# A change to a kernel

A Trainium2 kernel in raw Bass. Each change is traced through the code before it is run; then its result is given, and at the end why.

## The inputs

The reference program's inputs, by name, type and shape:

~~~text
x: float32 [16, 128, 256]
ctx_2048: float32 [16, 128, 256]
g_xattn: float32 [2]
g_ffn: float32 [2]
L0_xattn_time_decay: float32 [256]
L0_xattn_time_first: float32 [256]
L0_ffn_W_q: float32 [256, 128]
L0_ffn_keys: float32 [2, 64, 64]
L0_ffn_down_embed: float32 [512, 256]
L0_ffn_up_embed: float32 [512, 256]
L0_ffn_gate_w: float32 [256, 1024]
L0_ffn_up_w: float32 [256, 1024]
L0_ffn_down_w: float32 [1024, 256]
L1_xattn_Wq: float32 [256, 256]
L1_xattn_Wg: float32 [256, 256]
L1_xattn_bg: float32 [256]
L1_xattn_Wkv: float32 [512, 256]
L1_xattn_Wo: float32 [256, 256]
L1_ffn_expert_bias: float32 [8]
L1_ffn_gate_w: float32 [8, 256]
L1_ffn_w1: float32 [8, 128, 256]
L1_ffn_w2: float32 [8, 256, 128]
L1_ffn_w3: float32 [8, 128, 256]
L1_ffn_sw1: float32 [128, 256]
L1_ffn_sw2: float32 [256, 128]
L1_ffn_sw3: float32 [128, 256]
~~~

## The kernel

This version passes the check below. Parts that the changes do not touch are left out, as marked.

~~~python
from contextlib import ExitStack
import concourse.bass as bass
from concourse import mybir
ALU = mybir.AluOpType
ACT = mybir.ActivationFunctionType
F32 = mybir.dt.float32
F32R = mybir.dt.float32r
BF16 = mybir.dt.bfloat16
U32 = mybir.dt.uint32
AX_X = mybir.AxisListType.X
P = 128
NSEQ = 16
D = 256
C = D // P
GT = 4
GN = GT * P
NG = NSEQ // GT
NK = 64
TOPK = 8
NEXP = 512
EC = NEXP // P
HEADS = 16
HD = D // HEADS
HC = HEADS // C
KVW = P + HC
IC = 1024 // P
NE = 8
LN_EPS = 1e-5
Z_EPS = 1e-6
U_MOST = 60.0
LOWEST = -3.0e38
BANKS = 6
FIRST_MAINS = 3
GROUPS = [range(FIRST_MAINS), range(FIRST_MAINS, NG)]
TILES = NG * GT
def most_blocks(tiles):
    return (2 * P * tiles + NE * (P - 1)) // P
GROUP_BLOCKS = [most_blocks(len(mains) * GT) for mains in GROUPS]
GROUP_PAIRS = [(n + 1) // 2 for n in GROUP_BLOCKS]
PAIRS = sum(GROUP_PAIRS)
SENDS = 8
RESULTS = 6
ROW = D + 1
OUT_ROWS = 2 * P * TILES
LATER = KVW + TOPK * TOPK + C + (2 + C) * NE + TOPK + C * P + 4 * NK + NE * GT + GT + max(GROUP_BLOCKS) + P + 2 * TILES
PAD = P + 1
MAIN_FIRST = [0, 4, 8, 12]
WKV_FIRST = [0, 8, 4, 12]
MLP_UNITS = IC + EC
LAG = 3
RING = LAG + 1
UP = 2 * D
PEER_UP = D
UPS = IC * UP + EC * PEER_UP
def block_cols(w):
    return PEER_UP if w >= IC else UP
def block_at(w):
    return min(w, IC) * UP + max(w - IC, 0) * PEER_UP
def group_of(main):
    return 0 if main < FIRST_MAINS else 1
def pair_of(n):
    return (0, n) if n < GROUP_PAIRS[0] else (1, n - GROUP_PAIRS[0])
def pair_blocks(n):
    grp, i = pair_of(n)
    return min(2, GROUP_BLOCKS[grp] - 2 * i)
def steps(text):
    out = []
    for item in text.split(","):
        kind, g, *which = item.split()
        out += [(kind, int(g), int(part)) for part in which]
    return out
START = """wkv_in 0 0, setup 0 0, wkv_in 0 1, wkv_in 1 0, wkv_in 0 2, kv_k 0 0, kv_e 0 0, wkv_out 0 0, wkv_in 1 1, kv_k 0 1,
    wkv_out 0 1, wkv_in 1 2, wkv_out 0 2, kv_e 0 1, kv_v 0 0, kv_c 0 0, wkv_out 0 3 4, kv_k 0 2, kv_e 0 2, wkv_in 1 3,
    wkv_out 0 5, kv_v 0 1, kv_c 0 1, wkv_in 1 4, split 0 0, kv_k 0 3, kv_e 0 3, kv_v 0 2, kv_c 0 2, wkv_out 1 0,
    wkv_out 0 6 7, kv_k 1 0, kv_e 1 0, kv_v 0 3, kv_c 0 3, x_stats 0 0, split 0 1, wkv_out 1 1, kv_k 1 1, kv_e 1 1, kv_v 1 0,
    kv_c 1 0, mlp_in 0 0 1, mlp_in 0 2, kv_v 1 1, kv_k 1 2, wq 0 0, wkv_out 1 2, kv_c 1 1, kv_e 1 2, wkv_out 1 3 4"""
PLAN = {
    ("mlp", 0): {
        1: "wkv_out 1 5, casts 0 0, query 0 0",
        2: "wkv_out 1 6 7, x_stats 1 0, kv_v 1 2, kv_c 1 2, query 0 1",
        3: "route_in 2 1, route_in 2 2, query 2 0, wkv_in 2 0",
        4: "query 2 1, wkv_in 2 1, route 0 2 3, wkv_in 2 2 3 4",
        5: "route 0 4 5 6",
        6: "route 0 7 8, wkv_out 2 0",
        7: "wkv_out 2 1",
        8: "peer_in 0 0, wkv_out 2 2 3",
        9: "wkv_out 2 4 5",
        10: "wkv_out 2 6 7, x_stats 2 0, kv_k 1 3, kv_e 1 3",
        11: "mlp_in 1 0, kv_v 1 3, kv_c 1 3, kv_m 0 0 1 2 3",
        12: "mlp_in 1 1, route 1 2, kv_m 1 0 1 2 3",
        13: "mlp 0 14 15, mlp_in 1 2, route 1 3",
    },
    ("mlp", 1): {
        1: "mlp_out 0 0, route 1 4, kv_k 2 0, kv_e 2 0",
        2: "route 1 5, kv_k 2 1, kv_v 2 0, kv_c 2 0, kv_e 2 1",
        3: "route 1 6, wkv_in 3 0, kv_k 2 2, kv_v 2 1, kv_c 2 1, kv_e 2 2",
        4: "route 1 7, wkv_in 3 1, kv_k 2 3, kv_v 2 2, kv_c 2 2, kv_e 2 3",
        5: "wkv_in 3 2 3 4, route 1 8, kv_v 2 3, kv_c 2 3",
        6: "wkv_out 3 0 1",
        7: "wkv_out 3 2 3",
        8: "peer_in 1 0, wkv_out 3 4 5, query 1 0",
        9: "kv_k 3 0, kv_e 3 0, query 1 1",
        10: "wkv_out 3 6 7, x_stats 3 0, kv_k 3 1, kv_v 3 0, kv_c 3 0, kv_e 3 1, kv_m 2 0 1 2 3",
        11: "kv_k 3 2, kv_v 3 1, kv_c 3 1, kv_e 3 2, mlp_in 2 0",
        12: "kv_k 3 3, kv_v 3 2, kv_c 3 2, kv_e 3 3, clear 0 0, mlp_in 2 1",
        13: "mlp_in 2 2, kv_v 3 3, kv_c 3 3, kv_m 3 0 1 2 3, route_in 3 1, mlp 1 14 15, route_in 3 2, qg 0 0 1",
    },
# ... lines 108 to 138 left out
LAST = """mlp_out 3 0, attn_in 3 0, shared 0 0 1, shared 1 0, shared 2 0, attn_in 3 1, shared 1 1, shared 2 1,
# ... lines 140 to 144 left out
SCHED = steps(START)
for f in range(NG):
    for part in range(1, MLP_UNITS + 2):
# ... lines 148 to 152 left out
        if part in PLAN[("mlp", f)]:
            SCHED += steps(PLAN[("mlp", f)][part])
SCHED += steps(LAST)
APPLY = {"wkv_in": 1, "route_in": 1, "attn_in": 1, "moe_in": 1, "mlp_in": 0}
TRANSPOSE = {kind: part + 1 for kind, part in APPLY.items()}
OPEN_GROUPS = (0, 1)
DEN_SCALE = {(0, 0): 0, (0, 1): 1, (1, 0): 0, (1, 1): 2}
NORM_ACT = {("wkv_in", 1), ("mlp_in", 0)}
XN_ORDER = {s[:2]: n for n, s in enumerate(s for s in SCHED if APPLY.get(s[0]) == s[2])}
SPLIT_ORDER = {s: n for n, s in enumerate(s for s in XN_ORDER if s[0] == "mlp_in")}
STATS = ("wkv_in", "x_stats", "attn_in", "moe_in")
STATS_ORDER = {s[:2]: n for n, s in enumerate(s for s in SCHED if s[0] in STATS and s[2] == 0)}
XN_COUNT = {s: sum(1 for r, m in XN_ORDER.items() if m <= n and (r in NORM_ACT) == (s in NORM_ACT))
            for s, n in XN_ORDER.items()}
ALL_UNITS = [("mlp", f, u) for f in range(NG) for u in range(MLP_UNITS)]
QUERY_ORDER = [s[1] for s in SCHED if s[0] == "query" and s[2] == 0]
OWN_ROWS = (0, 1)
ROUTE_TURN = {s[1]: n for n, s in enumerate(s for s in SCHED if s[0] == "route" and s[2] == 2)}
HID_TURN = {s: n + 1 for n, s in enumerate(s for s in ALL_UNITS if s[2] >= IC)}
def wkv_seqs(g):
    return [WKV_FIRST[g] + t for t in range(GT)]
def main_seqs(f):
    return [MAIN_FIRST[f] + t for t in range(GT)]
def build(nc, io):
    with ExitStack() as ctx:
        def sb(name, shape, dt=F32):
            return ctx.enter_context(nc.sbuf_tensor(name, shape, dt))
        def sem(name):
            return ctx.enter_context(nc.semaphore(name))
        ring = [ctx.enter_context(nc.psum_tensor(f"ring{k}", [P, GN], F32)) for k in range(BANKS)]
        acc = [ctx.enter_context(nc.psum_tensor(f"acc{k}", [P, 2, D], F32)) for k in range(2)]
# ... lines 184 to 189 left out
        gates = small[:, P + 2 * C:]
# ... lines 191 to 193 left out
        def const(width):
            at[0] += width
            return later[:, at[0] - width:at[0]]
# ... lines 197 to 212 left out
        with nc.sbuf_tensor("ax_l", [P, C, GN], F32R) as ax_l:
            pass
        decay = sb("decay", [P, C, GT * PAD])
        ew = sb("ew", [P, C])
        bias_a = sb("bias_a", [P, C])
        own_weight = sb("own_weight", [P, C])
        minus_half = sb("minus_half", [P, GT])
        with nc.sbuf_tensor("qg_h", [P, C, UP], F32R) as qg_h:
# ... lines 221 to 225 left out
        with nc.sbuf_tensor("qg_l", [P, C, UP], F32R) as qg_l:
# ... lines 227 to 267 left out
        with nc.sbuf_tensor("ax_h", [P, C, GN], F32R) as ax_h:
# ... lines 269 to 313 left out
        with nc.sbuf_tensor("up_h", [P, UPS], F32R) as up_h:
# ... lines 315 to 317 left out
        x_rows = [nc.dram_tensor(f"x_rows{grp}", (n * P, ROW), F32, kind="Internal").ap()
                  for grp, n in enumerate(GROUP_BLOCKS)]
        y_rows = nc.dram_tensor("y_rows", (OUT_ROWS, D), F32, kind="Internal").ap()
# ... lines 321 to 355 left out
        act_setup = sem("act_setup")
        var_ready = sem("var_ready")
        rstd_ready = sem("rstd_ready")
        xn_ready = sem("xn_ready")
        xn_scaled = sem("xn_scaled")
        rstd_made = sem("rstd_made")
        high_ready = sem("high_ready")
        ev_ready = sem("ev_ready")
        first_values = sem("first_values")
        scanned = sem("scanned")
        own_scaled = sem("own_scaled")
        past_added = sem("past_added")
        recip_ready = sem("recip_ready")
        den_scaled = sem("den_scaled")
        den_ready = sem("den_ready")
        y_ready = sem("y_ready")
        k_ready = sem("k_ready")
        k_negative = sem("k_negative")
        k_parts = sem("k_parts")
        kv_masked = sem("kv_masked")
        diff_ready = sem("diff_ready")
# ... lines 377 to 407 left out
        def block_source(w):
            return io["w_mlp"][w] if w < IC else io["w_peer"][w - IC]
        place = {}
        last_xt_read = {}
        def full(eng, key):
            k, n = place[key]
            eng.wait_ge(bank_full[k], n)
            return ring[k]
        def freed(eng, key):
            k, n = place[key]
            eng.wait_ge(bank_free[k], n)
        def weigh_values(eng, g, c):
            ee_a, v = ee_a_of[g], v_of[g]
            eng.wait_ge(ctx_loaded[g], 16 * C)
            freed(eng, (("wkv_in", g), "T", c))
            va = ee_a[c][:, :, :].rearrange("p s (t j) -> p s t j", t=GT)[:, :, :, 1:]
            return eng.tensor_tensor(va[:, 0], va[:, 1], v[c][:, :].rearrange("p (t j) -> p t j", t=GT), ALU.mult)
        def by_token(words):
            return words.rearrange("p (t j) -> p t j", t=GT)[:, :, 1:]
        def past_of(g, c, s):
            return ee_b_of[g][c][:, s, :].rearrange("p (t j) -> p t j", t=GT)[:, :, 0:P]
        def k_made(eng, n):
            opened = len(OPEN_GROUPS) * GT
            eng.wait_ge(k_parts if n < opened else k_ready, n + 1 if n < opened else n + 1 - opened)
        def add_past(eng, g, c, s):
            own = by_token(ee_a_of[g][c][:, s, :])
            return eng.scalar_tensor_tensor(own, own, own_weight[:, c:c + 1], past_of(g, c, s), ALU.mult, ALU.add)
        def last_stats(step, seqs):
            if step in STATS_ORDER:
                return STATS_ORDER[step]
            return max(STATS_ORDER[("x_stats", g)] for g in range(NG) if set(seqs) & set(wkv_seqs(g)))
        def step_seqs(step):
            return (main_seqs(step[1]) if step[0] in ("mlp_in", "attn_in", "moe_in", "route_in") else
                    wkv_seqs(step[1]))
        def shifted(step):
            return any(last_stats(s, step_seqs(s)) == STATS_ORDER[step] or
                       s[0] != "wkv_in" and step[0] == "x_stats" and set(step_seqs(s)) & set(wkv_seqs(step[1]))
                       for s in NORM_ACT)
        def free_sem(key):
            return bank_free[place[key][0]]
        def unit_of(f, u):
            return f * MLP_UNITS + u
        def hidden_made(eng, n):
            kind, f, u = ALL_UNITS[n]
            if ALL_UNITS[n] in HID_TURN:
                eng.wait_ge(hid_ready, HID_TURN[ALL_UNITS[n]])
            else:
                freed(eng, ((kind, f), "B", u))
        def sent(eng, grp):
            for k in range(SENDS):
                done = sum(1 for g in range(GROUPS[grp][-1] + 1) for n in range(2 * GT) if (g * 2 * GT + n) % SENDS == k)
                eng.wait_ge(row_sent[k], 16 * done)
        def y_done(eng, n):
            for k in range(RESULTS):
                blocks = sum(pair_blocks(m) for m in range(k, n, RESULTS))
                if blocks:
                    eng.wait_ge(y_sent[k], 16 * blocks)
        def fetch_tile(eng, t):
            y_done(eng, PAIRS)
            if t >= 2:
                eng.wait_ge(y_added, 1)
            rows = slice(((NG - 1) * GT + t) * 2 * P, ((NG - 1) * GT + t + 1) * 2 * P)
            eng.dma_start(tile_homes[t // 2][:, t % 2, :, :],
                          y_rows[rows].rearrange("(a p) d -> p a d", p=P)).then_inc(tile_back[t], 16)
        def by_seq(words):
            return words.rearrange("p (a j h) -> p a h j", a=2, h=2)
        def halves(words):
            return words.rearrange("p (a h j) -> p a h j", a=2, h=2)
        def load_rows(eng, g, b):
            eng.dma_start(x_nat[:, b:b + 2, :], io["x"][b:b + 2].rearrange("b p d -> p b d")).then_inc(x_loaded[g], 16)
        def xt_wait(eng, n):
            if n > 0:
                k, turn = place[last_xt_read[n - 1]]
                eng.wait_ge(bank_full[k], turn)
# ... lines 482 to 488 left out
            def open_bank(key):
                k, n = uses[0] % BANKS, uses[0] // BANKS + 1
                uses[0] += 1
                place[key] = (k, n)
                if n > 1:
                    pe.wait_ge(bank_free[k], n - 1)
                return ring[k]
            def close_bank(key, last):
                last.then_inc(bank_full[place[key][0]], 1)
            def transpose_xn(step):
                n = XN_ORDER[step]
                pe.wait_ge(xn_scaled if step in NORM_ACT else xn_ready, XN_COUNT[step])
                for c in range(C):
                    key = (step, "T", c)
                    bank = open_bank(key)
                    for t in range(GT):
                        last = pe.transpose(bank[:, t * P:(t + 1) * P], xn[n % 2][:, t, c * P:(c + 1) * P], ident)
                    close_bank(key, last)
            def three_pass(out, wh, wl, xh, xl, first, final):
                pe.matmul(out, wl, xh, start=first, stop=False, skip_group_check=True)
                pe.matmul(out, wh, xl, start=False, stop=False, skip_group_check=True)
                return pe.matmul(out, wh, xh, start=False, stop=final, skip_group_check=True)
            def block_up(step, name, u, place_of):
                key = (step, name, u)
                bank = open_bank(key)
                first = block_at(u)
                for c in range(C):
                    cols = slice(first + place_of(c) * P, first + (place_of(c) + 1) * P)
                    last = three_pass(bank[:, :], up_h[:, cols], up_l[:, cols], xt_h[:, c, :], xt_l[:, c, :],
                                      c == 0, c == C - 1)
                close_bank(key, last)
                return key
            def down(f, u):
                n = unit_of(f, u)
                if u == 0 and f > 0:
                    pe.wait_ge(acc_free, 2 * f)
                hidden_made(pe, n)
                final = u == MLP_UNITS - 1
                for t in range(GT):
                    tok = slice(t * P, (t + 1) * P)
                    last = pe.matmul(acc[t // 2][:, t % 2, :], act_s[n % RING][:, tok], w_down[:, u, :],
                                     start=u == 0 and t % 2 == 0, stop=final, skip_group_check=True)
                last.then_inc(down_done, 1)
            def shared_down(step, g):
                pe.wait_ge(shared_ready, g + 1)
                for p in range(2):
                    key = (step, "S", p)
                    bank = open_bank(key)
                    for t in range(2):
                        tok = slice((2 * p + t) * P, (2 * p + t + 1) * P)
                        last = pe.matmul(bank[:, t * D:(t + 1) * D], hid_shared[g][:, tok], w_shared_down, start=t == 0,
                                         stop=True, skip_group_check=True)
                    close_bank(key, last)
            def transpose_blocks(n):
                pe.wait_ge(blocks_loaded[n % 4], 16 * (n // 4 + 1))
                key = (("blk", n), "T")
                bank = open_bank(key)
                for c in range(C):
                    for j in range(pair_blocks(n)):
                        last = pe.transpose(bank[:, (c * 2 + j) * P:(c * 2 + j + 1) * P],
                                            x_blocks[n % 4][:, j, c * P:(c + 1) * P], ident)
                close_bank(key, last)
            def block_expert(n, j):
                grp, i = pair_of(n)
                return pe.value_load(block_e[0:1, grp, 2 * i + j:2 * i + j + 1], min_val=0, max_val=NE - 1)
            def block_ups(n, experts):
                freed(pe, (("blk", n), "T"))
                key = (("blk", n), "U")
                bank = open_bank(key)
                for j, e in enumerate(experts):
                    for c in range(C):
                        last = pe.matmul(bank[:, j * 2 * P:(j + 1) * 2 * P], x_block_t[n % 2][:, c, j * P:(j + 1) * P],
                                         up_e[:, bass.ds(e * UP + c * 2 * P, 2 * P)], start=c == 0, stop=c == C - 1)
                close_bank(key, last)
            def transpose_hidden(n):
                freed(pe, (("blk", n), "U"))
                key = (("blk", n), "H")
                bank = open_bank(key)
                for j in range(pair_blocks(n)):
                    last = pe.transpose(bank[:, j * P:(j + 1) * P], hid_blocks[n % 2][:, j * P:(j + 1) * P], ident)
                close_bank(key, last)
            def block_downs(n, experts):
                freed(pe, (("blk", n), "H"))
                key = (("blk", n), "D")
                bank = open_bank(key)
                for j, e in enumerate(experts):
                    last = pe.matmul(bank[:, j * D:(j + 1) * D], hid_block_t[n % 2][:, j * P:(j + 1) * P],
                                     w_down[:, bass.ds(e, 1), :].rearrange("p u d -> p (u d)"), start=True, stop=True)
                close_bank(key, last)
            def spread(step, name, k):
                key = (step, name)
                bank = open_bank(key)
                pe.matmul(bank[:, :], sel_exps[:, k, :], exps_t_l[:, :], start=True, stop=False)
                last = pe.matmul(bank[:, :], sel_exps[:, k, :], exps_t_h[:, :], start=False, stop=True)
                close_bank(key, last)
# ... lines 584 to 586 left out
            def once(name, sem, n):
                if name not in first_use:
                    first_use.add(name)
                    pe.wait_ge(sem, n)
# ... lines 591 to 801 left out
        def _(act):
            def split_high(w):
                first, cols = block_at(w), block_cols(w)
                act.wait_ge(stage_loaded[w % 2], 32 * (w // 2 + 1))
                act.activation(up_h[:, first:first + cols], stage[w % 2][:, 0:cols], ACT.Copy).then_inc(wsplit_h, 1)
            def cast_consts():
                act.wait_ge(later_loaded, 16)
                act.wait_ge(sel_loaded, 48)
                act.activation(key_iota[:, :, :].rearrange("p a b -> p (a b)"), key_iota_f, ACT.Copy)
                act.activation(rank_w[:, :], rank_f, ACT.Copy)
                act.activation(bias_g[:, :], bg_cols, ACT.Copy, scale=0.5)
                act.wait_ge(pool_setup, 1)
                act.activation(identb[:, :], ident, ACT.Copy)
                act.activation(sel_picks[:, :, :].rearrange("k c p -> k (c p)"), sel_picks_f, ACT.Copy)
                act.activation(sel_exps[:, :, :].rearrange("k c p -> k (c p)"), sel_exps_f,
                               ACT.Copy).then_inc(casts_ready, 1)
            load_rows(act, 0, wkv_seqs(0)[2])
            act.dma_start(small[:, :], io["small"]).then_inc(small_loaded, 16)
            act.wait_ge(small_loaded, 16)
            act.activation(gates, gates, ACT.Tanh).then_inc(act_setup, 1)
            act.activation(ew[:, :], td, ACT.Exp).then_inc(act_link, 1)
            act.wait_ge(act_link, 1)
            act.activation(ew[:, :], ew[:, :], ACT.Exp, scale=-1.0).then_inc(act_setup, 1)
            act.wait_ge(dve_setup, 1)
            act.activation(own_weight[:, :], own_weight[:, :], ACT.Exp).then_inc(act_setup, 1)
            for kind, g, part in SCHED:
                step = (kind, g)
                ee_a, ee_b = ee_a_of[g], ee_b_of[g]
                if kind == "wkv_out":
                    for c in range(C):
                        if DEN_SCALE.get((g, c)) == part:
                            act.wait_ge(scanned, C * g + c + 1)
                            den = by_token(ee_a[c][:, 1, :])
                            act.activation(den, den, ACT.Copy, scale=own_weight[:, c:c + 1]).then_inc(den_scaled, 1)
                if APPLY.get(kind) == part and step in NORM_ACT:
                    n = XN_ORDER[step]
                    if n >= 2:
                        prev = [s for s, k in XN_ORDER.items() if k == n - 2][0]
                        full(act, (prev, "T", C - 1))
                    seqs = step_seqs(step)
# ... lines 842 to 854 left out
                    elif g == 3:
                        full(act, (("wkv_out", 2), "Y", 1))
                    for c in range(C):
                        bank = full(act, (step, "T", c))
                        act.activation(by_token(ee_a[c][:, 1, :]), bank[:, :].rearrange("p (t s) -> p t s", t=GT), ACT.Exp,
                                       bias=bias_a[:, c:c + 1]).then_inc(free_sem((step, "T", c)), 1)
                elif kind == "wkv_out" and part in (2, 4):
                    c = part // 2 - 1
                    act.wait_ge(scanned, C * g + c + 1)
                    own = by_token(ee_a[c][:, 0, :])
                    act.activation(own, own, ACT.Copy, scale=own_weight[:, c:c + 1]).then_inc(own_scaled, 1)
                elif kind == "kv_e":
                    n = g * GT + part
                    key = (("kv_k", g), "K", part)
                    bank = full(act, key)
                    if n >= 2:
                        prev = divmod(n - 2, GT)
                        full(act, (("kv_v", prev[0]), "V", prev[1]))
                    act.activation(k_e[n % 2][:, :], bank[:, 0:D], ACT.Relu, scale=-1.0).then_inc(k_negative, 1)
                    act.activation(k_r[n % 2][:, :], bank[:, 0:D], ACT.Relu)
                    act.activation(v_x[n % 2][:, :, 0:P], bank[:, D:].rearrange("p (c m) -> p c m", c=C),
                                   ACT.Copy).then_inc(free_sem(key), 1)
                    act.wait_ge(k_negative, n + 1)
                    act.activation(k_e[n % 2][:, :], k_e[n % 2][:, :], ACT.Exp, scale=-1.0).then_inc(k_parts, 1)
                elif kind == "kv_c":
                    key = (("kv_v", g), "V", part)
                    bank = full(act, key)
                    act.activation(kv_sum[:, wkv_seqs(g)[part], :], bank[:, 0:C * KVW], ACT.Copy).then_inc(free_sem(key), 1)
                elif kind == "split":
                    split_high(part)
                elif kind == "casts" and part == 0:
                    cast_consts()
                elif kind == "route_in" and part == 2:
                    for c in range(C):
                        bank = full(act, (step, "T", c))
                        act.activation(rx[c], bank[:, :], ACT.Copy).then_inc(free_sem((step, "T", c)), 1)
                elif kind == "wq":
                    act.wait_ge(later_loaded, 16)
                    act.activation(wq_h[:, :, :], wq0, ACT.Copy).then_inc(wq_high, 1)
                elif kind == "query" and part == 0:
                    bank = full(act, (step, "Q"))
                    n = QUERY_ORDER.index(g)
                    if n > 0:
                        full(act, (("query", QUERY_ORDER[n - 1]), "R"))
                    act.activation(q_t[:, :], bank[:, :], ACT.Copy).then_inc(free_sem((step, "Q")), 1)
                elif kind == "query":
                    bank = full(act, (step, "R"))
# ... lines 902 to 907 left out
                elif kind == "route" and part == 4:
                    act.wait_ge(diff_ready, ROUTE_TURN[g] + 1)
                    act.activation(pair_d[:, :, :], pair_d[:, :, :], ACT.Exp)
                    act.activation(exps[:, g, :, 0:TOPK + NK], exps[:, g, :, 0:TOPK + NK], ACT.Exp).then_inc(exp_ready, 1)
                elif kind == "mlp_in" and part == 2:
                    xt_wait(act, SPLIT_ORDER[step])
                    for c in range(C):
                        bank = full(act, (step, "T", c))
                        act.activation(xt_h[:, c, :], bank[:, :], ACT.Copy).then_inc(high_ready, 1)
                elif kind == "qg":
                    act.wait_ge(attn_loaded, 32)
                    full(act, (("kv_k", NG - 1), "K", GT - 1))
                    act.activation(qg_h[:, part, :], wqg[:, part, :], ACT.Copy).then_inc(qg_high, 1)
                elif kind == "attn_in" and part == 2:
                    for c in range(C):
                        bank = full(act, (step, "T", c))
                        act.activation(ax_h[:, c, :], bank[:, :], ACT.Copy).then_inc(attn_high, 1)
                elif kind == "moe_in" and part == 2:
                    for c in range(C):
                        bank = full(act, (step, "T", c))
                        act.activation(xt_f[:, c, :], bank[:, :], ACT.Copy).then_inc(free_sem((step, "T", c)), 1)
                elif kind == "attn" and part < 2:
                    c = part
# ... lines 931 to 952 left out
                                   ACT.Copy).then_inc(free_sem((("peer_in", g), "PT")), 1)
# ... lines 954 to 985 left out
                elif kind == "blk":
# ... lines 987 to 1006 left out
                    if 2 <= n <= PAIRS + 1:
# ... lines 1008 to 1011 left out
                        wide = pair_blocks(n - 2) * P
                        act.activation(hid_block_t[n % 2][:, 0:wide], bank[:, 0:wide], ACT.Copy).then_inc(free_sem(key), 1)
                    if n >= 3:
                        key = (("blk", n - 3), "D")
# ... lines 1016 to 1020 left out
                        act.activation(y_blocks[(n - 3) % RESULTS][:, 0:wide], bank[:, 0:wide], ACT.Copy,
                                       scale=gates[:, 3:4]).then_inc(free_sem(key), 1)
        @block.vector
        def _(dve):
            links = [0]
            def link(ins):
                links[0] += 1
                ins.then_inc(dve_link, 1)
                dve.wait_ge(dve_link, links[0])
            def free(key, ins):
                ins.then_inc(free_sem(key), 1)
                freed(dve, key)
            def moments(step, seqs):
                n = STATS_ORDER[step] % 2
                kept = mean_rstd[:, seqs[0]:seqs[0] + GT, :] if step[0] == "x_stats" else mv[:, n, :, :]
                for t, b in enumerate(seqs):
                    last = dve.bn_stats(stats[:, n, t, :], x_nat[:, b, :])
                link(last)
                for t in range(GT):
                    last = dve.bn_aggr(kept[:, t, :], stats[:, n, t, :])
                link(last)
                if shifted(step):
                    dve.tensor_scalar(minus_mean[:, n, :], kept[:, :, 0], -1.0, None, ALU.mult)
                dve.tensor_scalar(var_eps[:, n, :], kept[:, :, 1], LN_EPS, None, ALU.add).then_inc(var_ready, 1)
            def normalize(step, seqs):
                n = XN_ORDER[step]
                if n >= 2:
                    prev = [s for s, k in XN_ORDER.items() if k == n - 2][0]
                    full(dve, (prev, "T", C - 1))
                o = last_stats(step, seqs)
                dve.wait_ge(rstd_ready, o + 1)
                for t, b in enumerate(seqs):
                    if step[0] in ("route_in", "mlp_in"):
                        m, r = mean_rstd[:, b, 0:1], rstd2[:, b:b + 1]
                    else:
                        m, r = mv[:, o % 2, t, 0:1], rstd[:, o % 2, t:t + 1]
                    last = dve.tensor_scalar(xn[n % 2][:, t, :], x_nat[:, b, :], m, r, ALU.subtract, ALU.mult)
                last.then_inc(xn_ready, 1)
            def residual(out, bank, gate):
                return dve.scalar_tensor_tensor(out, bank, gates[:, gate:gate + 1], out, ALU.mult, ALU.add)
            for kind, g, part in SCHED:
# ... lines 1062 to 1065 left out
                if kind == "setup":
                    dve.wait_ge(small_loaded, 16)
                    link(dve.tensor_scalar(bias_a[:, :], tf, 0.0, U_MOST, ALU.max, ALU.min))
                    dve.tensor_scalar(bias_a[:, :], bias_a[:, :], -1.0, None, ALU.mult)
                    dve.tensor_scalar(own_weight[:, :], tf, U_MOST, -U_MOST, ALU.min, ALU.max).then_inc(dve_setup, 1)
                    dve.wait_ge(act_setup, 3)
                    dve.wait_ge(pool_setup, 1)
                    for c in range(C):
# ... lines 1074 to 1076 left out
                elif step in STATS_ORDER and part == 0:
                    if kind == "wkv_in":
                        dve.wait_ge(x_loaded[g], 32)
                    moments(step, seqs)
                elif APPLY.get(kind) == part and step not in NORM_ACT:
                    normalize(step, seqs)
                elif kind == "wkv_out" and part < 6:
                    if part < 2:
                        c = part
                        freed(dve, (("wkv_in", g), "T", c))
                        for s in (1, 0):
                            if s == 0 and (g > 0 or c > 0):
                                dve.wait_ge(ev_ready, C * g + c)
                            last = dve.tensor_tensor_scan(ee_b[c][:, s, :], decay[:, c, :], ee_a[c][:, s, :], 0.0,
                                                          ALU.mult, ALU.add)
                        last.then_inc(scanned, 1)
                    else:
                        c, half = divmod(part - 2, 2)
                        den = by_token(ee_a[c][:, 1, :])[:, half * GT // 2:(half + 1) * GT // 2, :]
                        if half == 0:
                            dve.wait_ge(scanned, C * g + c + 1)
                            if (g, c) in DEN_SCALE:
                                dve.wait_ge(den_ready, C * g + c + 1)
                            else:
                                link(add_past(dve, g, c, 1))
                        last = dve.reciprocal(den, den)
                        if half:
                            last.then_inc(recip_ready, 1)
                elif step == ("wkv_in", 0) and part == 2:
                    weigh_values(dve, 0, 0).then_inc(first_values, 1)
                    dve.wait_ge(first_values, 1)
                elif kind == "wkv_out":
                    p = part - 6
                    bank = full(dve, (step, "Y", p))
                    b = seqs[2 * p]
                    free((step, "Y", p), residual(x_nat[:, b:b + 2, :].rearrange("p t d -> p (t d)"), bank[:, :], 0))
                elif kind == "route" and part == 2:
                    for half in range(2):
# ... lines 1115 to 1127 left out
                elif kind == "route" and part == 4:
# ... lines 1129 to 1134 left out
                    dve.tensor_tensor(exps[:, g, :, TOPK:TOPK + NK], logits[:, 4:8, :],
                                      top_v[:, 4:8, 0:1].broadcast_to([P, 4, NK]), ALU.subtract).then_inc(diff_ready, 1)
                    dve.wait_ge(diff_ready, ROUTE_TURN[g] + 1)
                elif kind == "route" and part == 5:
# ... lines 1139 to 1177 left out
                elif kind == "attn_in" and part == 2:
                    for c in range(C):
                        dve.wait_ge(attn_high, C * g + c + 1)
                        bank = full(dve, (step, "T", c))
                        dve.tensor_tensor(ax_l[:, c, :], bank[:, :], ax_h[:, c, :].bitcast(F32),
                                          ALU.subtract).then_inc(free_sem((step, "T", c)), 1)
                elif kind == "mlp_in" and part == 2:
                    n = SPLIT_ORDER[step]
# ... lines 1186 to 1195 left out
                                      ALU.subtract).then_inc(free_sem((("peer_in", g), "ET")), 1)
# ... lines 1197 to 1385 left out
        def _(pool):
            def split_low(w):
                first, cols = block_at(w), block_cols(w)
                low = up_l[:, first:first + cols]
                pool.wait_ge(wsplit_h, w + 1)
                pool.tensor_tensor(low, stage[w % 2][:, 0:cols], up_h[:, first:first + cols].bitcast(F32),
                                   ALU.subtract).then_inc(wsplit_l, 1)
            pool.memset(minus_half[:, :], -0.5)
            pool.memset(ones[:, :], 1.0)
# ... lines 1395 to 1405 left out
            for kind, g, part in SCHED:
# ... lines 1407 to 1424 left out
                elif kind == "wkv_in" and (part == 2 and g == 0 or part > 2):
                    weigh_values(pool, g, C - 1 if g == 0 else part - 3).then_inc(ev_ready, 1)
                elif kind == "kv_e" and g not in OPEN_GROUPS:
                    n = g * GT + part
# ... lines 1429 to 1431 left out
                    if g == 0 and part == 0:
                        pool.wait_ge(later_loaded, 16)
                    freed(pool, (("kv_v", g), "V", part))
                    rows = kv_sum[:, wkv_seqs(g)[part], :].rearrange("p (c m) -> p c m", c=C)
                    pool.tensor_tensor(rows, rows, head_mask.unsqueeze(1).broadcast_to([P, C, KVW]),
                                       ALU.mult).then_inc(kv_masked, 1)
                elif kind == "wkv_out" and part in (0, 1, 2, 4):
                    for c in range(C):
                        if DEN_SCALE.get((g, c)) == part:
                            den = by_token(ee_a[c][:, 1, :])
                            pool.wait_ge(den_scaled, C * g + c + 1)
                            pool.tensor_tensor(den, den, past_of(g, c, 1), ALU.add).then_inc(den_ready, 1)
                    if part >= 2:
                        c = part // 2 - 1
                        y = by_token(ee_a[c][:, 0, :])
                        pool.wait_ge(own_scaled, C * g + c + 1)
                        pool.tensor_tensor(y, y, past_of(g, c, 0), ALU.add).then_inc(past_added, 1)
                elif kind == "wkv_out" and part in (3, 5):
                    c = part // 2 - 1
                    y = by_token(ee_a[c][:, 0, :])
                    pool.wait_ge(past_added, C * g + c + 1)
                    pool.wait_ge(recip_ready, C * g + c + 1)
                    pool.tensor_tensor(y, y, by_token(ee_a[c][:, 1, :]), ALU.mult).then_inc(y_ready, 1)
                elif kind == "split":
                    split_low(part)
                elif kind == "wq":
                    pool.wait_ge(wq_high, 1)
                    pool.tensor_tensor(wq_l[:, :, :], wq0, wq_h[:, :, :].bitcast(F32), ALU.subtract).then_inc(wq_low, 1)
                elif kind == "qg":
                    pool.wait_ge(qg_high, part + 1)
                    pool.tensor_tensor(qg_l[:, part, :], wqg[:, part, :], qg_h[:, part, :].bitcast(F32),
                                       ALU.subtract).then_inc(qg_low, 1)
                elif kind == "clear":
                    pool.wait_ge(k_parts, NSEQ)
# ... lines 1466 to 1488 left out
        def _(sp):
            def load_x(g):
                for p in range(2):
                    b = wkv_seqs(g)[2 * p]
                    load_rows(sp, g, b)
            def load_block(w):
                if w >= MLP_UNITS:
                    return
                if w >= 2:
                    sp.wait_ge(wsplit_l, w - 1)
                cols = block_cols(w)
                sp.dma_start(stage[w % 2][:, 0:cols], block_source(w)[:, 0:cols]).then_inc(stage_loaded[w % 2], 16)
                sp.dma_start(w_down[:, w, :], block_source(w)[:, cols:]).then_inc(stage_loaded[w % 2], 16)
            def load_ctx(g):
                for c in range(C):
                    sp.dma_start(v_of[g][c][:, :], io["ctx_t"][g, :, c, :]).then_inc(ctx_loaded[g], 16)
            def load_pair(n):
                if n >= PAIRS:
                    return
                grp, i = pair_of(n)
                sent(sp, grp)
                if n >= 4:
                    full(sp, (("blk", n - 4), "T"))
                    sp.wait_ge(home_ready, n - 3)
                wide = pair_blocks(n)
                sp.dma_start(x_blocks[n % 4][:, 0:wide, :],
                             x_rows[grp][i * 2 * P:(i * 2 + wide) * P].rearrange("(j p) d -> p j d", p=P)).then_inc(
                    blocks_loaded[n % 4], 16)
# ... lines 1517 to 1529 left out
            for kind, g, part in SCHED:
                step = (kind, g)
                if step == ("kv_k", 0) and part == GT - 1:
                    sp.wait_ge(first_values, 1)
                    sp.wait_ge(ev_ready, C - 1)
                    full(sp, (step, "K", GT - 1))
# ... lines 1536 to 1581 left out
def kernel(**inputs):
# ... lines 1583 to 1586 left out
    def chunked(w):
        return np.ascontiguousarray(w.reshape(-1, P, w.shape[-1]).transpose(1, 0, 2))
    def blocks(ups, down):
        up = np.stack(ups).reshape(len(ups), C, P, -1, P).transpose(3, 2, 1, 0, 4)
        return np.concatenate([up.reshape(-1, P, C * len(ups) * P), down.reshape(-1, P, D)], 2)
    def everywhere(v):
        return np.ascontiguousarray(np.broadcast_to(v, (P,) + v.shape))
# ... lines 1594 to 1613 left out
    arrays = {
# ... lines 1615 to 1619 left out
        "later": np.concatenate([
# ... lines 1621 to 1623 left out
            everywhere(np.tile(np.minimum(np.arange(GT, dtype=f32), 1), NE)),
# ... lines 1625 to 1640 left out
    for name, v in arrays.items():
        v = np.ascontiguousarray(v)
        feeds[f"in_{name}"] = v
        io[name] = nc.dram_tensor(f"in_{name}", v.shape, mybir.dt.from_np(v.dtype), kind="ExternalInput").ap()
    io["out"] = nc.dram_tensor("out_x", (NSEQ, P, D), F32, kind="ExternalOutput").ap()
# ... lines 1646 to 1649 left out
~~~

## The check

Each version is built for the chip and then run in the instruction-level simulator with its race detector on. The run must end, and the outputs must be finite and agree with the reference within bounds. A version can fail by a data race, a semaphore race, a deadlock, NaN or inf, wrong values, a read of memory that it has not written, or a refusal by the build. The simulator fills memory that was never written with NaN and refuses most reads of bytes that still belong to an earlier tile. The race detector takes semaphore waits and drains, with what follows from them, as order. Queue order serves between TensorE's matmuls and transposes, except in the row-tile case below; on another engine it does not order a compute instruction's write after an earlier compute instruction's read, whatever the distance. It also counts as data races, when nothing orders them, two engines on one PSUM bank and 32-partition quadrant, reads included; two matmuls from different row tiles of one tiling mode into one bank and quadrant; and two Pool instructions in which different Q7 cores both read or both write the same 16 partitions, the cores being counted from each operand's start partition. A wait on an engine's compute instruction covers its earlier compute instructions. Most reads of SBUF or PSUM bytes last written under another tensor's name are refused, padding included.

## Change 1, to the kernel above

~~~diff
--- before.py
+++ after.py
@@ -69,36 +69,36 @@
         kind, g, *which = item.split()
         out += [(kind, int(g), int(part)) for part in which]
     return out
-START = """wkv_in 0 0, setup 0 0, wkv_in 0 1, wkv_in 1 0, wkv_in 0 2, kv_k 0 0, kv_e 0 0, wkv_out 0 0, wkv_in 1 1, kv_k 0 1,
-    wkv_out 0 1, wkv_in 1 2, wkv_out 0 2, kv_e 0 1, kv_v 0 0, kv_c 0 0, wkv_out 0 3 4, kv_k 0 2, kv_e 0 2, wkv_in 1 3,
-    wkv_out 0 5, kv_v 0 1, kv_c 0 1, wkv_in 1 4, split 0 0, kv_k 0 3, kv_e 0 3, kv_v 0 2, kv_c 0 2, wkv_out 1 0,
-    wkv_out 0 6 7, kv_k 1 0, kv_e 1 0, kv_v 0 3, kv_c 0 3, x_stats 0 0, split 0 1, wkv_out 1 1, kv_k 1 1, kv_e 1 1, kv_v 1 0,
-    kv_c 1 0, mlp_in 0 0 1, mlp_in 0 2, kv_v 1 1, kv_k 1 2, wq 0 0, wkv_out 1 2, kv_c 1 1, kv_e 1 2, wkv_out 1 3 4"""
+START = """wkv_in 0 0, setup 0 0, wkv_in 0 1, wkv_in 0 2, wkv_in 1 0, kv_k 0 0 1, wkv_out 0 0 2, wkv_out 0 1, kv_k 0 2, wkv_out 0 3 4,
+    wkv_in 1 1, kv_k 0 3, wkv_out 0 5, kv_e 0 0, wkv_in 1 2, kv_e 0 1, kv_v 0 0, kv_c 0 0, wkv_in 1 3 4, split 0 0, wkv_out 0 6 7,
+    kv_v 0 1, kv_e 0 2, kv_c 0 1, kv_k 1 0, x_stats 0 0, kv_v 0 2, kv_e 0 3, kv_c 0 2, wkv_out 1 0, kv_v 0 3, kv_e 1 0, kv_c 0 3,
+    split 0 1, wkv_out 1 1, kv_k 1 1, kv_v 1 0, kv_c 1 0, mlp_in 0 0 1, mlp_in 0 2, kv_k 1 2, kv_e 1 1, wkv_out 1 2, kv_v 1 1, kv_c 1 1,
+    kv_e 1 2, wkv_out 1 3 4, wq 0 0"""
 PLAN = {
     ("mlp", 0): {
         1: "wkv_out 1 5, casts 0 0, query 0 0",
         2: "wkv_out 1 6 7, x_stats 1 0, kv_v 1 2, kv_c 1 2, query 0 1",
-        3: "route_in 2 1, route_in 2 2, query 2 0, wkv_in 2 0",
-        4: "query 2 1, wkv_in 2 1, route 0 2 3, wkv_in 2 2 3 4",
+        3: "kv_k 1 3, route_in 2 1, route_in 2 2, kv_e 1 3, query 2 0, wkv_in 2 0",
+        4: "query 2 1, wkv_in 2 1, route 0 2 3, wkv_in 2 2 3 4, kv_v 1 3, kv_c 1 3",
         5: "route 0 4 5 6",
         6: "route 0 7 8, wkv_out 2 0",
-        7: "wkv_out 2 1",
-        8: "peer_in 0 0, wkv_out 2 2 3",
-        9: "wkv_out 2 4 5",
-        10: "wkv_out 2 6 7, x_stats 2 0, kv_k 1 3, kv_e 1 3",
-        11: "mlp_in 1 0, kv_v 1 3, kv_c 1 3, kv_m 0 0 1 2 3",
+        7: "wkv_out 2 2",
+        8: "peer_in 0 0, wkv_out 2 1, kv_k 2 0 1",
+        9: "wkv_out 2 3 4 5, kv_e 2 0 1",
+        10: "wkv_out 2 6 7, x_stats 2 0, kv_v 2 0 1, kv_c 2 0 1",
+        11: "mlp_in 1 0, kv_m 0 0 1 2 3",
         12: "mlp_in 1 1, route 1 2, kv_m 1 0 1 2 3",
         13: "mlp 0 14 15, mlp_in 1 2, route 1 3",
     },
     ("mlp", 1): {
-        1: "mlp_out 0 0, route 1 4, kv_k 2 0, kv_e 2 0",
-        2: "route 1 5, kv_k 2 1, kv_v 2 0, kv_c 2 0, kv_e 2 1",
-        3: "route 1 6, wkv_in 3 0, kv_k 2 2, kv_v 2 1, kv_c 2 1, kv_e 2 2",
-        4: "route 1 7, wkv_in 3 1, kv_k 2 3, kv_v 2 2, kv_c 2 2, kv_e 2 3",
-        5: "wkv_in 3 2 3 4, route 1 8, kv_v 2 3, kv_c 2 3",
-        6: "wkv_out 3 0 1",
-        7: "wkv_out 3 2 3",
-        8: "peer_in 1 0, wkv_out 3 4 5, query 1 0",
+        1: "mlp_out 0 0, route 1 4",
+        2: "route 1 5, kv_k 2 2, kv_e 2 2",
+        3: "route 1 6, wkv_in 3 0, kv_k 2 3, kv_v 2 2, kv_c 2 2, kv_e 2 3",
+        4: "route 1 7, wkv_in 3 1, kv_v 2 3, kv_c 2 3",
+        5: "wkv_in 3 2 3 4, route 1 8",
+        6: "wkv_out 3 0 2 1",
+        7: "wkv_out 3 3 4",
+        8: "wkv_out 3 5, peer_in 1 0, query 1 0",
         9: "kv_k 3 0, kv_e 3 0, query 1 1",
         10: "wkv_out 3 6 7, x_stats 3 0, kv_k 3 1, kv_v 3 0, kv_c 3 0, kv_e 3 1, kv_m 2 0 1 2 3",
         11: "kv_k 3 2, kv_v 3 1, kv_c 3 1, kv_e 3 2, mlp_in 2 0",
@@ -156,8 +156,8 @@
 APPLY = {"wkv_in": 1, "route_in": 1, "attn_in": 1, "moe_in": 1, "mlp_in": 0}
 TRANSPOSE = {kind: part + 1 for kind, part in APPLY.items()}
 OPEN_GROUPS = (0, 1)
-DEN_SCALE = {(0, 0): 0, (0, 1): 1, (1, 0): 0, (1, 1): 2}
-NORM_ACT = {("wkv_in", 1), ("mlp_in", 0)}
+NUM_DVE = (0,)
+NORM_ACT = {("wkv_in", 1), ("wkv_in", 2), ("mlp_in", 0)}
 XN_ORDER = {s[:2]: n for n, s in enumerate(s for s in SCHED if APPLY.get(s[0]) == s[2])}
 SPLIT_ORDER = {s: n for n, s in enumerate(s for s in XN_ORDER if s[0] == "mlp_in")}
 STATS = ("wkv_in", "x_stats", "attn_in", "moe_in")
@@ -362,11 +362,14 @@
         high_ready = sem("high_ready")
         ev_ready = sem("ev_ready")
         first_values = sem("first_values")
-        scanned = sem("scanned")
         own_scaled = sem("own_scaled")
         past_added = sem("past_added")
-        recip_ready = sem("recip_ready")
+        den_scanned = sem("den_scanned")
+        num_scanned = sem("num_scanned")
         den_scaled = sem("den_scaled")
+        den_log = sem("den_log")
+        guess_ready = sem("guess_ready")
+        guess_applied = sem("guess_applied")
         den_ready = sem("den_ready")
         y_ready = sem("y_ready")
         k_ready = sem("k_ready")
@@ -818,7 +821,8 @@
             load_rows(act, 0, wkv_seqs(0)[2])
             act.dma_start(small[:, :], io["small"]).then_inc(small_loaded, 16)
             act.wait_ge(small_loaded, 16)
-            act.activation(gates, gates, ACT.Tanh).then_inc(act_setup, 1)
+            act.activation(gates[:, 0:1], gates[:, 0:1], ACT.Tanh, scale=-1.0)
+            act.activation(gates[:, 1:], gates[:, 1:], ACT.Tanh).then_inc(act_setup, 1)
             act.activation(ew[:, :], td, ACT.Exp).then_inc(act_link, 1)
             act.wait_ge(act_link, 1)
             act.activation(ew[:, :], ew[:, :], ACT.Exp, scale=-1.0).then_inc(act_setup, 1)
@@ -827,12 +831,6 @@
             for kind, g, part in SCHED:
                 step = (kind, g)
                 ee_a, ee_b = ee_a_of[g], ee_b_of[g]
-                if kind == "wkv_out":
-                    for c in range(C):
-                        if DEN_SCALE.get((g, c)) == part:
-                            act.wait_ge(scanned, C * g + c + 1)
-                            den = by_token(ee_a[c][:, 1, :])
-                            act.activation(den, den, ACT.Copy, scale=own_weight[:, c:c + 1]).then_inc(den_scaled, 1)
                 if APPLY.get(kind) == part and step in NORM_ACT:
                     n = XN_ORDER[step]
                     if n >= 2:
@@ -858,11 +856,27 @@
                         bank = full(act, (step, "T", c))
                         act.activation(by_token(ee_a[c][:, 1, :]), bank[:, :].rearrange("p (t s) -> p t s", t=GT), ACT.Exp,
                                        bias=bias_a[:, c:c + 1]).then_inc(free_sem((step, "T", c)), 1)
-                elif kind == "wkv_out" and part in (2, 4):
-                    c = part // 2 - 1
-                    act.wait_ge(scanned, C * g + c + 1)
-                    own = by_token(ee_a[c][:, 0, :])
-                    act.activation(own, own, ACT.Copy, scale=own_weight[:, c:c + 1]).then_inc(own_scaled, 1)
+                elif kind == "wkv_out" and part == 2:
+                    for c in range(C):
+                        act.wait_ge(den_scanned, C * g + c + 1)
+                        if g == 0 and c == 0:
+                            act.wait_ge(first_values, 1)
+                        else:
+                            act.wait_ge(ev_ready, C * g + c)
+                        den = by_token(ee_a[c][:, 1, :])
+                        act.activation(den, den, ACT.Copy, scale=own_weight[:, c:c + 1]).then_inc(den_scaled, 1)
+                elif kind == "wkv_out" and part == 3:
+                    for c in range(C):
+                        guess = past_of(g, c, 1)
+                        act.wait_ge(den_ready, C * g + c + 1)
+                        act.activation(guess, by_token(ee_a[c][:, 1, :]), ACT.Ln).then_inc(den_log, 1)
+                        act.wait_ge(den_log, C * g + c + 1)
+                        act.activation(guess, guess, ACT.Exp, scale=-1.0).then_inc(guess_ready, 1)
+                elif kind == "wkv_out" and part == 4 and g not in NUM_DVE:
+                    for c in range(C):
+                        act.wait_ge(num_scanned, C * g + c + 1)
+                        own = by_token(ee_a[c][:, 0, :])
+                        act.activation(own, own, ACT.Copy, scale=own_weight[:, c:c + 1]).then_inc(own_scaled, 1)
                 elif kind == "kv_e":
                     n = g * GT + part
                     key = (("kv_k", g), "K", part)
@@ -1080,32 +1094,37 @@
                     moments(step, seqs)
                 elif APPLY.get(kind) == part and step not in NORM_ACT:
                     normalize(step, seqs)
-                elif kind == "wkv_out" and part < 6:
-                    if part < 2:
-                        c = part
+                elif kind == "wkv_out" and part == 0:
+                    if g == 0:
+                        weigh_values(dve, 0, 0).then_inc(first_values, 1)
+                    for c in range(C):
                         freed(dve, (("wkv_in", g), "T", c))
-                        for s in (1, 0):
-                            if s == 0 and (g > 0 or c > 0):
-                                dve.wait_ge(ev_ready, C * g + c)
-                            last = dve.tensor_tensor_scan(ee_b[c][:, s, :], decay[:, c, :], ee_a[c][:, s, :], 0.0,
-                                                          ALU.mult, ALU.add)
-                        last.then_inc(scanned, 1)
-                    else:
-                        c, half = divmod(part - 2, 2)
-                        den = by_token(ee_a[c][:, 1, :])[:, half * GT // 2:(half + 1) * GT // 2, :]
-                        if half == 0:
-                            dve.wait_ge(scanned, C * g + c + 1)
-                            if (g, c) in DEN_SCALE:
-                                dve.wait_ge(den_ready, C * g + c + 1)
-                            else:
-                                link(add_past(dve, g, c, 1))
-                        last = dve.reciprocal(den, den)
-                        if half:
-                            last.then_inc(recip_ready, 1)
-                elif step == ("wkv_in", 0) and part == 2:
-                    weigh_values(dve, 0, 0).then_inc(first_values, 1)
-                    dve.wait_ge(first_values, 1)
-                elif kind == "wkv_out":
+                        dve.tensor_tensor_scan(ee_b[c][:, 1, :], decay[:, c, :], ee_a[c][:, 1, :], 0.0, ALU.mult,
+                                               ALU.add).then_inc(den_scanned, 1)
+                elif kind == "wkv_out" and part == 1:
+                    if g == 0:
+                        dve.wait_ge(first_values, 1)
+                    for c in range(C):
+                        if g > 0 or c > 0:
+                            dve.wait_ge(ev_ready, C * g + c)
+                        dve.tensor_tensor_scan(ee_b[c][:, 0, :], decay[:, c, :], ee_a[c][:, 0, :], 0.0, ALU.mult,
+                                               ALU.add).then_inc(num_scanned, 1)
+                elif kind == "wkv_out" and part == 4 and g in NUM_DVE:
+                    for c in range(C):
+                        dve.wait_ge(num_scanned, C * g + c + 1)
+                        add_past(dve, g, c, 0).then_inc(past_added, 1)
+                elif kind == "wkv_out" and part == 5:
+                    for c in range(C):
+                        den = by_token(ee_a[c][:, 1, :])
+                        dve.wait_ge(guess_ready, C * g + c + 1)
+                        last = dve.tensor_tensor(den, den, past_of(g, c, 1), ALU.mult)
+                    link(last)
+                    for c in range(C):
+                        y = by_token(ee_a[c][:, 0, :])
+                        dve.wait_ge(guess_applied, C * g + c + 1)
+                        dve.scalar_tensor_tensor(y, by_token(ee_a[c][:, 1, :]), 2.0, y, ALU.subtract,
+                                                 ALU.mult).then_inc(y_ready, 1)
+                elif kind == "wkv_out" and part >= 6:
                     p = part - 6
                     bank = full(dve, (step, "Y", p))
                     b = seqs[2 * p]
@@ -1435,23 +1454,22 @@
                     rows = kv_sum[:, wkv_seqs(g)[part], :].rearrange("p (c m) -> p c m", c=C)
                     pool.tensor_tensor(rows, rows, head_mask.unsqueeze(1).broadcast_to([P, C, KVW]),
                                        ALU.mult).then_inc(kv_masked, 1)
-                elif kind == "wkv_out" and part in (0, 1, 2, 4):
-                    for c in range(C):
-                        if DEN_SCALE.get((g, c)) == part:
-                            den = by_token(ee_a[c][:, 1, :])
-                            pool.wait_ge(den_scaled, C * g + c + 1)
-                            pool.tensor_tensor(den, den, past_of(g, c, 1), ALU.add).then_inc(den_ready, 1)
-                    if part >= 2:
-                        c = part // 2 - 1
+                elif kind == "wkv_out" and part == 2:
+                    for c in range(C):
+                        den = by_token(ee_a[c][:, 1, :])
+                        pool.wait_ge(den_scaled, C * g + c + 1)
+                        pool.tensor_tensor(den, den, past_of(g, c, 1), ALU.add).then_inc(den_ready, 1)
+                elif kind == "wkv_out" and part == 4 and g not in NUM_DVE:
+                    for c in range(C):
                         y = by_token(ee_a[c][:, 0, :])
-                        pool.wait_ge(own_scaled, C * g + c + 1)
+                        pool.wait_ge(own_scaled, C * (g - len(NUM_DVE)) + c + 1)
                         pool.tensor_tensor(y, y, past_of(g, c, 0), ALU.add).then_inc(past_added, 1)
-                elif kind == "wkv_out" and part in (3, 5):
-                    c = part // 2 - 1
-                    y = by_token(ee_a[c][:, 0, :])
-                    pool.wait_ge(past_added, C * g + c + 1)
-                    pool.wait_ge(recip_ready, C * g + c + 1)
-                    pool.tensor_tensor(y, y, by_token(ee_a[c][:, 1, :]), ALU.mult).then_inc(y_ready, 1)
+                elif kind == "wkv_out" and part == 5:
+                    for c in range(C):
+                        y = by_token(ee_a[c][:, 0, :])
+                        pool.wait_ge(guess_ready, C * g + c + 1)
+                        pool.wait_ge(past_added, C * g + c + 1)
+                        pool.tensor_tensor(y, y, past_of(g, c, 1), ALU.mult).then_inc(guess_applied, 1)
                 elif kind == "split":
                     split_low(part)
                 elif kind == "wq":
~~~

### Trace

1. Hunks in order.
 - START and PLAN: steps are reordered; wkv_out parts are regrouped (0 and 2 before 1), and kv_k, kv_v, kv_e, kv_c are moved.
 - Constants: DEN_SCALE is removed, NUM_DVE = (0,) is added, and ("wkv_in", 2) joins NORM_ACT.
 - Semaphores: scanned and recip_ready go; den_scanned, num_scanned, den_log, guess_ready and guess_applied come.
 - Scalar: gates[:, 0:1] gets tanh of the negated input; wkv_out parts 2, 3 and 4 are rewritten with Ln and Exp.
 - Vector: weigh_values(0,0) moves to wkv_out 0 0; parts 0, 1, 4 and 5 are rewritten.
 - Pool: parts 2, 4 and 5 are rewritten.

2. Arithmetic of the new part. den = own_weight*e + past. The guess is exp(-ln(den)), about 1/den. Vector forms q = den*guess, Pool forms y = num*guess, and Vector forms (q - 2)*y = -(2 - q)*guess*num, a Newton step with the sign flipped. The scalar gate 0 is tanh(-x) = -tanh(x), and `residual(..., bank[:, :], 0)` uses gate 0 for wkv_out. Signs cancel, provided gate 0 is used nowhere else. Printed uses are gate 0 in wkv_out and `gates[:, 3:4]` in blk; other uses are left out. The Trainium skill gives Exp a 400 ULP budget and one set that holds both exp and ln; the Newton step squares such an error away.

3. Range of Ln. Is den positive and normal? e = exp(k + bias) with bias from `bias_a`, and own_weight = exp of a value clamped to ±60. The old code took a reciprocal of the same den. For ordinary den, ln is finite. Error of exp(-ln den): absolute error in ln is scaled, giving perhaps 1e-5; squared is negligible. A poor Ln would show here, but nothing printed says it is poor.

4. Vector part 0, group 0: `weigh_values(dve, 0, 0).then_inc(first_values, 1)` waits ctx_loaded[0] and freed(("wkv_in",0),"T",0), the scalar Exp. It writes va[:, 0], reading va[:, 1]. Then the scans read ee_a[c][:, 1, :] for c = 0, 1, each after freed. Output is ee_b[c][:, 1, :]. Reading is shared with weigh_values, so no conflict. Is the place key known? TensorE's block comes first in the text and fills `place`; TRANSPOSE for wkv_in is part 2, and wkv_in 0 2 precedes wkv_out 0 0 in SCHED.

5. The pad columns of ee_a. Scans run over GT*PAD columns; `by_token` skips column 0 of each tile. The pads are set in left-out setup lines, and the old scan read them too. past_of takes 0:P of each PAD, the shifted scan. The guess is written to past_of positions in ee_b[:, 1], that is, 0:P. Does the next group's scan overwrite it? Where a later g uses the same ee_b, its scan rewrites it whole, so column values do not linger.

6. Scalar part 2, group 0: for c = 0 it waits den_scanned ≥ 1 and first_values ≥ 1; for c = 1 den_scanned ≥ 2 and ev_ready ≥ 1. It overwrites den = ee_a[c][:, 1] tokens. Readers of the old e: the Vector scan (covered by den_scanned) and weigh_values (first_values for c = 0 on Vector; ev_ready for Pool). Pool's first ev_ready is for group 0, c = 1: `C - 1 if g == 0`, at wkv_in 0 2. Group 1: ev_ready comes at wkv_in 1 3 and 1 4, giving values 2 and 3. c = 0 waits C*1+0 = 2 and c = 1 waits 3. These agree.

7. Vector part 1: g = 0, c = 0 waits first_values; c = 1 waits ev_ready ≥ 1; g = 1 waits 2 and 3. Writes ee_b[c][:, 0]. Does anything still use ee_b[:, 0] of an earlier group? ee_a_of and ee_b_of are left out, so whether groups share buffers is not printed. If group 2 reuses group 0's buffers, its earlier uses ended at y_ready and TensorE's reads before the residual. The ee_b[:, 1] guess of the earlier group was read by Vector (q, linked) and by Pool (guess_applied waited by Vector). ee_b[:, 0] was read by Pool's add (past_added, then Pool's guess_applied, waited on Vector). For group 0 Vector itself read past through add_past, with past_added incremented; Pool waits past_added, increments guess_applied, and Vector waits it. All ordered ahead of later scans.

8. Pool part 2: waits den_scaled ≥ C*g+c+1, adds past_of(…,1), increments den_ready. The past was written by the Vector scan; Scalar waited den_scanned before den_scaled, so order is carried. Scalar part 3 waits den_ready, reads den, and overwrites past_of(…,1), whose only reader was Pool's add: ordered. The second Exp waits den_log at its own count: 1, 2 for g = 0 and 7, 8 for g = 3. Correct.

9. Part 4. Group 0 runs on Vector: `dve.wait_ge(num_scanned, C*g+c+1)` covers its own scan, and add_past reads y written by weigh_values. For c = 1 that was Pool's, with ev_ready waited in part 1. past_added becomes 1, 2. The in-place y write follows the num scan's read, waited. For g = 1: Scalar waits num_scanned ≥ 3, scales, own_scaled 1; Pool waits C*(1-1)+0+1 = 1. g = 3: 2*2+1+1 = 6, correct. past_added mixes Vector (1, 2) and Pool (3 onward). Can a Pool increment fill a wait meant for Vector's? Pool's part 5 for group 0 waits past_added ≥ 2 before Pool reaches group 1 part 4, so Vector's two are in. ee_a[:, 0] writes by Scalar versus the scan: num_scanned waited.

10. Does first_values get semaphored oddly with SP? SP's `kv_k 0 3` waits first_values, ev_ready 1 and the last K bank before, apparently, loading into v's place. In the new START Vector's weigh comes earlier than the kv_k steps on Vector; SP does not block Vector. SP waiting is harmless unless something Vector needs before is loaded later by SP; weigh_values needs only ctx_loaded[0].

11. Part 5. Vector waits guess_ready ≥ 1, 2, multiplies den in place by the guess. den readers: Scalar's Ln, ahead of guess_ready. `link(last)` covers both products. Pool waits guess_ready and past_added, multiplies y, increments guess_applied. Vector waits guess_applied and writes y with y_ready. For g = 0 the past_added was Vector's own; before it Vector's write to y, then Pool, then Vector: ordered. y_ready counts: one per c, 2g+c+1 as before; TensorE's consumer is left out, with old increments on Pool also one per c. Pool multiply is float with both inputs in SBUF; legal. scalar_tensor_tensor with immediate 2.0 legal.

12. The order in part placement: group 2 runs 0, 2, 1, 3, 4, 5 in PLAN; group 3 runs 0, 2, 1, 3, 4, 5; group 1 runs 0, 1, 2, 3, 4, 5. Group 0: "wkv_out 0 0 2, wkv_out 0 1, …3 4,…5". TensorE's Y matmuls at part 6 (left out) or 5 come after. Deadlock check for group 0: Scalar at part 2 waits first_values and ev_ready 1, both issued by steps before. Scalar part 3 waits den_ready from Pool part 2, earlier. Vector part 5 waits guess_applied from Pool part 5, same step; Pool needs Scalar part 3 and Vector part 4, earlier. Scalar's wkv_in 1 1 sits after part 4. No cycle.

13. NORM_ACT gains ("wkv_in", 2). Scalar normalises group 2, xn_scaled counts come from XN_COUNT, computed from SCHED. Lines 842 to 854 hold the scalar body. shifted() gates minus_mean: wkv_in steps satisfy last_stats(s) == STATS_ORDER[step] for wkv_in 2, so minus_mean is written. Any hard-coded count in the left-out body is not visible. xn reuse: the Scalar waits `full(act, (prev,"T",1))`, and Vector likewise. minus_mean[n] reuse, slot n = STATS_ORDER % 2: Vector's rewrite two stats later must follow Pool's use; x_stats steps also write it if shifted. Order in START and PLAN: wkv_in 0, wkv_in 1, x_stats 0, x_stats 1, wkv_in 2 (orders 0 to 4), then x_stats 2 (5), wkv_in 3 (6). wkv_in 3 is not shifted, yet var_eps and rstd slot 0 are rewritten. Does Vector's moments(wkv_in 3) follow Scalar's normalisation of wkv_in 2? Vector's wkv_out 2 0 waited freed(wkv_in 2, T), Scalar's Exp after it. For minus_mean slot 1: x_stats 0 (order 2) is slot 0, wkv_in 1 (order 1) slot 1; x_stats 1 (order 3) slot 1 follows wkv_out 1 0. Covered.

14. Bank order and kv_k dispersion. kv_k 0 0 to 3 are opened before the kv_e steps that free them. Count banks in START after wkv_in 0 2 (T0, T1: uses 0, 1): TensorE opens K00, K01 (uses 2, 3), K02 (4), K03 (5), perhaps at other points; then wkv_in 1 2 opens T0, T1 at uses 6 and 7, banks 0 and 1, freed by the group 0 Exp. kv_v 0 0 is use 8, bank 2, freed by kv_e 0 0, scheduled earlier. wkv_out 0 6 7 are uses 9 and 10 on banks 3 and 4: K01 is freed by kv_e 0 1 (earlier), but bank 4 holds K02, freed by kv_e 0 2, which stands after wkv_out 0 6 7 and kv_v 0 1 in SCHED. Does kv_e 0 2 on Scalar need something later? It needs full(kv_v 0 0), already issued. Scalar has no wait on Y, so it proceeds; Vector waits Y1, which waits bank 4. Then kv_v 0 1 is use 11, bank 5, holding K03, freed by kv_e 0 3, which needs `full(act, (("kv_v", 0), "V", 1))` since n = 3, prev = 1. So V01 needs bank 5, freed only by kv_e 0 3, and kv_e 0 3 waits for V01. That is a cycle, if use numbering is as counted.

15. Recheck the numbering. Other openers between: wkv_in transposes C = 2 banks each, kv_k one, kv_v one, Y one each per part. If TensorE issues Y in wkv_out 6 and 7: 0,1 T; 2..5 K; 6,7 T; 8 V00; 9,10 Y; 11 V01 on bank 5 with K03. TensorE's loop body is left out, and it may issue at shifted places: the old schedule gives kv_k 1 0 and so on with similar spacing. If Y opens were placed in another part (say both at part 5 or 6), the numbers before V01 change only if Y came before V00: at part 5 Y would be uses 6 and 7, T 8 and 9 (banks 2, 3), V00 10 (bank 4, K02, whose kv_e 0 2 waits V00 itself). Also a cycle for that order: kv_e 0 2 has n = 2, waiting V00. Does kv_e wait for V of n-2 with bank released late? It frees the K bank only after that wait. A TensorE list that is run through SCHED differently is hidden, and an author of a tuned schedule would have met a deadlock in the build. If kv_v is the only opener after Y 6 and the second Y opens after V01, then V01 takes bank 4 with K02, freed by kv_e 0 2, no cycle; but 6 and 7 both precede kv_v 0 1 in the printed SCHED. Does ring use include bank 5? BANKS = 6, yes; `open_bank` cycles strictly.

16. Does kv_e 0 3 free late? `v_x` activation incs free_sem after full of V01 on the Scalar, in queue order. The wait stands ahead. So K03's bank 5 is not freed before V01 is filled, and V01's open waits `bank_free[5]` ≥ 1. The old schedule: T 0,1; wkv_in 1 2 came after K00, K01: 2, 3 K; T 4, 5; V00 6 (bank 0); K02 7; V01 8; no such tie. Only hidden lines could reorder TensorE's opens.

17. Weighing. The division chain, its semaphores and signs hold. The ring order yields V01 on bank 5, held by K03, whose release waits for V01. That stands on TensorE opening in SCHED order, which the printed openers suggest though the loop is left out. If so, TensorE, Scalar and then all stop on every schedule. The forecast is a deadlock, with a pass if TensorE's hidden loop opens in another order.

Verdict before the run: it deadlocks (chance of passing: 30 in 100).

### Result

The version deadlocked.

~~~text
DeadlockException: Deadlock detected!
simulate(): machine quiescent with 29 timeline(s) still parked — deadlock:
  core 0 I-107: parked on SemWait { wait: SyncWait { sync_type: semaphore, id: 111, ant_name: Some("bank_free5"), wait_mode: sem_ge_imm, wait_value: Some(1), wait_reg: None }, receive_overhead_ns: 29 }
  core 0 I-3663: parked on SemWait { wait: SyncWait { sync_type: semaphore, id: 105, ant_name: Some("bank_full5"), wait_mode: sem_ge_imm, wait_value: Some(2), wait_reg: None }, receive_overhead_ns: 8 }
  core 0 I-4731: parked on SemWait { wait: SyncWait { sync_type: semaphore, id: 136, ant_name: Some("high_ready"), wait_mode: sem_ge_imm, wait_value: Some(1), wait_reg: None }, receive_overhead_ns: 11 }
  core 0 I-6470: parked on SemWait { wait: SyncWait { sync_type: semaphore, id: 202, ant_name: Some("wsplit_h"), wait_mode: sem_ge_imm, wait_value: Some(2), wait_reg: None }, receive_overhead_ns: 35 }
[cut]
~~~

## Trying a fix

Step 14 found this cycle: `bank_free5` at 1 is TensorE opening V01, and `bank_full5` at 2 is likely Scalar's wait for V01, first met at `kv_c 0 1`. The cut message names no engine. V01 must open before Y, and `kv_e 0 3` must run before the second Y needs its bank.

~~~diff
--- before.py
+++ after.py
@@ -71,6 +71,6 @@
     return out
 START = """wkv_in 0 0, setup 0 0, wkv_in 0 1, wkv_in 0 2, wkv_in 1 0, kv_k 0 0 1, wkv_out 0 0 2, wkv_out 0 1, kv_k 0 2, wkv_out 0 3 4,
-    wkv_in 1 1, kv_k 0 3, wkv_out 0 5, kv_e 0 0, wkv_in 1 2, kv_e 0 1, kv_v 0 0, kv_c 0 0, wkv_in 1 3 4, split 0 0, wkv_out 0 6 7,
-    kv_v 0 1, kv_e 0 2, kv_c 0 1, kv_k 1 0, x_stats 0 0, kv_v 0 2, kv_e 0 3, kv_c 0 2, wkv_out 1 0, kv_v 0 3, kv_e 1 0, kv_c 0 3,
+    wkv_in 1 1, kv_k 0 3, wkv_out 0 5, kv_e 0 0, wkv_in 1 2, kv_e 0 1, kv_v 0 0, kv_c 0 0, wkv_in 1 3 4, split 0 0, kv_v 0 1,
+    kv_e 0 2, kv_e 0 3, wkv_out 0 6 7, kv_c 0 1, kv_k 1 0, x_stats 0 0, kv_v 0 2, kv_c 0 2, wkv_out 1 0, kv_v 0 3, kv_e 1 0, kv_c 0 3,
     split 0 1, wkv_out 1 1, kv_k 1 1, kv_v 1 0, kv_c 1 0, mlp_in 0 0 1, mlp_in 0 2, kv_k 1 2, kv_e 1 1, wkv_out 1 2, kv_v 1 1, kv_c 1 1,
     kv_e 1 2, wkv_out 1 3 4, wq 0 0"""
~~~

V01 becomes use 9 on bank 3, which `kv_e 0 1` frees. The Y banks become 4 and 5, freed by `kv_e 0 2` and `kv_e 0 3`, whose waits for V00 and V01 are then met. The later printed openers keep their numbers. The risks are a left-out step that depends on the old order, and a race or wrong value in the rewritten division that the deadlock hid. A pass is more likely than not. Chance of passing: 72 in 100.

The patched version passed the check.

The pass bears out the ring cycle and the open order; the patched version was not run on a chip. The patch cures the fault and keeps the rewritten division. TensorE gives up opening both Y banks ahead of V01, and Scalar `kv_c 0 1` ahead of `kv_e 0 3`. "must run before the second Y needs its bank" is too strong: with `kv_v 0 1` alone moved ahead of Y, the printed waits can all be met too. "V01 must open before Y" is too strong as well: if V01 opened between the two Y banks, it would take bank 4, which `kv_e 0 2` frees, and by the printed waits that is no cycle. Neither of these orders was run.

## Why change 1 failed

The deciding rule is in `open_bank`: six banks are taken strictly in turn, and an open waits for the previous holder's release. `if n >= 2` in `kv_e` makes the release of a K bank wait for the V two places back, so that V may not be the open that reuses the K's bank. In the first kernel V01 was use 8, bank 2, and stood ahead of K03's open.

The simulator stopped, not the build, so the program exists; its semaphore waits can never be met, and a chip would hang too (not run).

The trace in hindsight. The forecast before the run of change 1 was right, and steps 14 and 16 decided it. Step 10 is false in "comes earlier than the kv_k steps": `kv_k 0 0 1, wkv_out 0 0 2` puts two of the four kv_k steps of group 0 ahead of the moved weighing. Step 14 followed `kv_e 0 3` and passed over `kv_c 0 1`, which makes the same wait earlier on Scalar. Steps 15 and 17 left TensorE's open order doubtful because its loop is left out; the run fits SCHED order. Step 15 is also false in "would have met a deadlock in the build": this version was built, and the deadlock was reported only by `simulate()`. Steps 5, 7 and 13 rested partly on left-out lines; the patched version leaves those parts alone, and its pass speaks for them in the simulator.

To carry over. When a schedule is reordered over a ring of banks taken strictly in turn, number every open and check that the release of the bank's previous holder, with all earlier waits on the releasing engine, does not need the bank being opened.
